# A change to a kernel

A Trainium2 kernel in raw Bass. Each change is traced through the code before it is run; then its result is given, and at the end why.

## The inputs

From the reference program:

~~~python
kernel_name = 'mk_early_fusion_d4_tok_img256_r4_21d20f'
~~~

The reference program's inputs, by name, type and shape:

~~~text
x: float32 [64, 64, 64, 3]
txt: float32 [64, 32, 64]
L0_tok_input_grid: float32 [64, 64, 2]
L0_tok_P_w: float32 [5, 32]
L0_tok_P_b: float32 [32]
L0_tok_spec_wr: float32 [4, 32, 32, 16, 16]
L0_tok_spec_wi: float32 [4, 32, 32, 16, 16]
L0_tok_conv_w: float32 [4, 32, 32, 3, 3]
L0_tok_conv_b: float32 [4, 32]
L0_tok_Q1_w: float32 [32, 32]
L0_tok_Q1_b: float32 [32]
L0_tok_Q2_w: float32 [32, 1]
L0_tok_Q2_b: float32 [1]
L0_attn_Wq: float32 [64, 512]
L0_attn_bq: float32 [512]
L0_attn_Wk: float32 [64, 512]
L0_attn_bk: float32 [512]
L0_attn_Wv: float32 [64, 512]
L0_attn_bv: float32 [512]
L0_attn_Wu: float32 [512, 64]
L0_attn_bu: float32 [64]
L0_ffn_gate_w: float32 [64, 16]
L0_ffn_gate_b: float32 [16]
L0_ffn_w1: float32 [16, 64, 128]
L0_ffn_b1: float32 [16, 128]
L0_ffn_w2: float32 [16, 128, 64]
L0_ffn_b2: float32 [16, 64]
L0_ffn_gamma: float32 [64]
L0_ffn_beta: float32 [64]
L1_attn_W_qk: float32 [2, 64, 64]
L1_attn_b_qk: float32 [2, 64]
L1_attn_W_v: float32 [64, 64]
L1_attn_b_v: float32 [64]
L1_attn_gamma: float32 [64]
L1_attn_beta: float32 [64]
L1_ffn_gate_w: float32 [64, 8]
L1_ffn_gate_b: float32 [8]
L1_ffn_w1: float32 [8, 64, 256]
L1_ffn_b1: float32 [8, 256]
L1_ffn_w2: float32 [8, 256, 64]
L1_ffn_b2: float32 [8, 64]
L2_attn_e: float32 [4, 512, 64]
L2_attn_p: float32 [512, 64]
L2_attn_ln_scale: float32 [64]
L2_attn_W_q: float32 [8, 64, 64]
L2_attn_W_k: float32 [8, 64, 64]
L2_attn_W_v: float32 [8, 64, 64]
L2_attn_W_o: float32 [64, 512]
L2_attn_gamma: float32 [1, 8, 1, 1]
L2_ffn_sW1: float32 [64, 64]
L2_ffn_sb1: float32 [64]
L2_ffn_sW2: float32 [64, 128]
L2_ffn_sb2: float32 [128]
L2_ffn_sW3: float32 [128, 64]
L2_ffn_sb3: float32 [64]
L2_ffn_eW1: float32 [4, 64, 128]
L2_ffn_eb1: float32 [4, 128]
L2_ffn_eW2: float32 [4, 128, 64]
L2_ffn_eb2: float32 [4, 64]
L2_ffn_eW3: float32 [4, 64, 64]
L2_ffn_eb3: float32 [4, 64]
L2_ffn_gW: float32 [64, 4]
L2_ffn_gb: float32 [4]
L3_attn_Wq: float32 [64, 64]
L3_attn_Wk: float32 [64, 64]
L3_attn_Wv: float32 [64, 64]
L3_attn_w_mlp: float32 [32]
L3_attn_b_mlp: float32 [1]
L3_ffn_Wq_pk: float32 [64, 512]
L3_ffn_pk_keys: float32 [2, 64, 8, 32]
L3_ffn_Wq: float32 [64, 512]
L3_ffn_keys_table: float32 [32768, 64]
L3_ffn_values_table: float32 [32768, 64]
L3_ffn_Wo: float32 [512, 64]
~~~

## The kernel

This version passes the check below. Parts that the changes do not touch are left out, as marked.

~~~python
import itertools
from contextlib import ExitStack
import concourse.bass as bass
from concourse import mybir
F32 = mybir.dt.float32
BF16 = mybir.dt.bfloat16
ALU = mybir.AluOpType
ACT = mybir.ActivationFunctionType
AX = mybir.AxisListType
T, S, E, G = 96, 64, 64, 4
NG = S // G
TG = T * G
# ... lines 13 to 19 left out
    def sem(self, name):
        self.sems.append(self.enter_context(self.nc.semaphore(name)))
        return self.sems[-1]
# ... lines 23 to 28 left out
            def _(sp):
                for s in self.sems:
                    sp.sem_clear(s)
# ... lines 32 to 35 left out
        def _(sp):
            for s in sems:
                sp.sem_inc(s, BASE)
class Link:
    def __init__(self, eng, sem, n, per, first=0):
        self.eng, self.sem, self.n, self.per, self.k, self.first = eng, sem, n, per, 0, first
# ... lines 42 to 53 left out
def over(x, n):
    return x.unsqueeze(2).to_broadcast([x.shape[0], x.shape[1], n])
# ... lines 56 to 60 left out
        self.xn = ctx.enter_context(nc.sbuf_tensor(f"{tag}_xn", [T, G, 128], F32))
        self.xt = ctx.enter_context(nc.sbuf_tensor(f"{tag}_xt", [E + 1, TG], F32))
# ... lines 63 to 66 left out
        self.xt_ready = ctx.sem(f"{tag}_xt_ready")
# ... lines 68 to 118 left out
def build_tokenizer(nc, d, H, gp_sems):
    NG, NB, PIX, LAYERS = 16, 8, 4096, 4
    ROWS, RING, AHEAD = 66, 4, 3
# ... lines 122 to 124 left out
        def sb(name, shape):
            return ctx.enter_context(nc.sbuf_tensor(f"ft_{name}", shape, F32))
        def ps(name):
            return ctx.enter_context(nc.psum_tensor(f"ft_{name}", [128, 512], F32))
        def sem(name):
            return ctx.sem(f"ft_{name}")
# ... lines 131 to 137 left out
        ident = sb("ident", [128, 128])
# ... lines 139 to 143 left out
        consts = [(ident, "ident"), (dft_w, "dft_w"), (dft_h, "dft_h"), (conv_0, "conv_0"), (lift_t, "lift_t"),
                  (conv_w, "conv_w"), (conv_b, "conv_b"), (q1_w, "q1_w"), (q1_b, "q1_b"), (q2_w, "q2_w"), (q2_b, "q2_b"),
                  (inv_h, "inv_h"), (inv_w, "inv_w")]
# ... lines 147 to 149 left out
        xt = sb("xt", [128, 2, 512])
# ... lines 151 to 159 left out
        tiles = [anew[:], zt[:].rearrange("p a b c -> p (a b c)")]
# ... lines 161 to 164 left out
        consts_in, txt_in, border_out, pad_zero = sem("consts_in"), sem("txt_in"), sem("border_out"), sem("pad_zero")
# ... lines 166 to 179 left out
        xt_done, xt_ready, line_done, line_ready = sem("xt_done"), sem("xt_ready"), sem("line_done"), sem("line_ready")
# ... lines 181 to 183 left out
        block = ctx.block()
# ... lines 185 to 714 left out
def build_attention(nc, d, H, tag, gauss):
    PER_CHUNK = 4 * G
    TURN, VALUE, PROJECT = (None, 2, 3) if gauss else (2, 3, 4)
    R, NORM_AT, DEV_AT = 3, (1, 3, 5, 6, 8), 7
    with Stage(nc) as ctx:
        def sb(name, shape, dtype=F32):
            return ctx.enter_context(nc.sbuf_tensor(f"{tag}_{name}", shape, dtype))
        def sem(name):
            return ctx.sem(f"{tag}_{name}")
# ... lines 724 to 726 left out
        ident = sb("ident", [128, 128])
        wqk, wv, wo = sb("wqk", [128, 8, 128]), sb("wv", [128, 512]), sb("wo", [128, 4, E])
        consts = [(ident, "ident"), (wqk, f"{tag}_wqk"), (wv, f"{tag}_wv"), (wo, f"{tag}_wo")]
# ... lines 730 to 737 left out
            top, ntop, sums = sb("top", [T, 2, 2, 4]), sb("ntop", [T, 2, 2, 4]), sb("sums", [T, R, 2, 4])
            consts += [(bqk, f"{tag}_bqk"), (bv, f"{tag}_bv"), (bu, f"{tag}_bu"), (mask, "mask_strict")]
        st, xc, sq = sb("st", [T, 4, PER_CHUNK]), sb("xc", [T, PER_CHUNK, E]), sb("xsq", [T, PER_CHUNK, E])
        xn = sb("xn", [T, 2, PER_CHUNK, E])
        xt = sb("xt", [128, 2, 2, T])
# ... lines 743 to 746 left out
        consts_in, cast, bias_done, bias_ready = sem("consts_in"), sem("cast"), sem("bias_done"), sem("bias_ready")
        chain_dve, chain_att = sem("chain_dve"), sem("chain_att")
        var_ready, std_ready, xn_ready, h_based = sem("var_ready"), sem("std_ready"), sem("xn_ready"), sem("h_based")
        turned, xt_ready = sem("turned"), sem("xt_ready")
# ... lines 751 to 754 left out
        block = ctx.block()
# ... lines 756 to 759 left out
        def _(sp):
            for dst, name in consts:
                sp.dma_start(dst[:], d[name]).then_inc(consts_in, 16)
        @block.tensor
        def _(pe):
# ... lines 765 to 799 left out
            def scores(i):
# ... lines 801 to 820 left out
                if gauss:
                    for h in range(HEADS):
                        rows, j = slice(64 * (h % 2), 64 * (h % 2) + 64), h // 2
# ... lines 824 to 834 left out
            def values(i):
# ... lines 836 to 839 left out
                for h in range(HEADS):
                    rows, j = slice(64 * (h % 2), 64 * (h % 2) + 64), h // 2
# ... lines 842 to 873 left out
        def _(act):
# ... lines 875 to 891 left out
            def exponent(i, b):
# ... lines 893 to 899 left out
                for j in range(4):
                    e = act.activation(p[:, i % R, b, T * j:T * j + T], SC[i % 2][0:T, b, T * j:T * j + T], ACT.Exp,
                                       bias=ntop[:, i % 2, b, j:j + 1], scale=0.125, accum_out=sums[:, i % R, b, j:j + 1])
# ... lines 903 to 924 left out
        def _(pool):
            pool.wait_ge(consts_in, 16 * len(consts))
            if gauss:
                pool.tensor_scalar(wqk[:], wqk[:], scale[:], None, ALU.mult)
                pool.tensor_scalar(wv[:], wv[:], scale[:], None, ALU.mult).then_inc(cast, 1)
                return
            pool.tensor_copy(ident16[:], ident[0:T, 0:T])
            pool.tensor_copy(mask16[:], mask[:]).then_inc(cast, 1)
            pool.wait_ge(bias_ready, 1)
            def base(c):
                h = H[:, PER_CHUNK * c:PER_CHUNK * (c + 1), :]
                pool.wait_ge(var_ready, c + 1)
                pool.tensor_tensor(h, h, bu[:].unsqueeze(1).to_broadcast([T, PER_CHUNK, E]), ALU.add).then_inc(h_based, 1)
            base(0)
            for i in range(S):
                pool.wait_ge(sum_ready, i + 1)
                now = p[:, i % R].rearrange("t b (h k) -> t (b h) k", h=4)
                pool.tensor_tensor(now, now, over(sums[:, i % R].rearrange("t b h -> t (b h)"), T), ALU.mult
                                   ).then_inc(p_ready, 1)
                if i % PER_CHUNK == DEV_AT and i + PER_CHUNK - DEV_AT < S:
                    base(i // PER_CHUNK + 1)
# ... lines 946 to 1020 left out
class Router:
    PAD, MARK = -1e30, -3e38
    def __init__(self, ctx, nc, tag, experts):
        def sb(name, shape):
            return ctx.enter_context(nc.sbuf_tensor(f"{tag}_{name}", shape, F32))
        def sem(name):
            return ctx.sem(f"{tag}_{name}")
# ... lines 1028 to 1088 left out
    def turned(self, act, n, bank, bf16=None):
# ... lines 1090 to 1093 left out
def build_routed_mlp(nc, d, H, tag, experts, capacity):
    X, FH, Q = experts, 16 // experts, 4
    PAIRS = X // 2
    if capacity is None:
        AHEAD, RING = 2, 3
# ... lines 1099 to 1102 left out
    else:
        AHEAD, RING = 2, 3
# ... lines 1105 to 1110 left out
    with Stage(nc) as ctx:
        def sb(name, shape):
            return ctx.enter_context(nc.sbuf_tensor(f"{tag}_{name}", shape, F32))
        def sem(name):
            return ctx.sem(f"{tag}_{name}")
        psum = [ctx.enter_context(nc.psum_tensor(f"{tag}_ps{k}", [128, 512], F32)) for k in range(4)]
        misc, fin, Y = psum[0], psum[1], psum[2:4]
        HB = [ctx.enter_context(nc.psum_tensor(f"{tag}_hb{k}", [128, 2, 512], F32)) for k in range(2)]
        scratch = nc.dram_tensor(f"{tag}_share_scratch", [NG, X, 4, T], F32).ap()
        ident, twice = sb("ident", [128, 128]), sb("twice", [128, E])
# ... lines 1121 to 1123 left out
        consts = [(ident, "ident"), (twice, "twice"), (gate, f"{tag}_gate"), (gate_b, f"{tag}_gate_b"),
                  (w1, f"{tag}_w1"), (b1, f"{tag}_b1"), (w2, f"{tag}_w2"), (b2, f"{tag}_b2")]
        st, xc, sq = sb("st", [T, 4, Q * G]), sb("xc", [T, Q * G, E]), sb("sq", [T, Q * G, E])
        xn = sb("xn", [T, 2, Q * G, E])
        xt = sb("xt", [128, RING, 2, T])
# ... lines 1129 to 1143 left out
            before, kept = sb("before", [T, G + 1, X]), sb("kept", [T, G, X])
# ... lines 1145 to 1147 left out
        consts_in, chain_dve, chain_pool = sem("consts_in"), sem("chain_dve"), sem("chain_pool")
        xn_ready, turned, xt_ready = sem("xn_ready"), sem("turned"), sem("xt_ready")
# ... lines 1150 to 1157 left out
        block = ctx.block()
# ... lines 1159 to 1161 left out
        def _(sp):
            for dst, name in consts:
                sp.dma_start(dst[:], d[name]).then_inc(consts_in, 16)
            for m in range(NG):
                u = m % RING
                sp.wait_ge(combt_ready, m + 1)
                for k in range(4):
                    sp.dma_start(scratch[m, :, k, :], combt[X * k:X * k + X, u, :]).then_inc(share_out, 16)
                sp.wait_ge(share_out, 64 * (m + 1))
                if m >= RING:
                    sp.wait_ge(part_ready, PAIRS * (m - RING + 1))
                for k in range(2):
                    src = scratch[m].rearrange("(p two) s t -> two p (s t)", two=2)[k:k + 1]
                    sp.dma_start(share[64 * k:64 * k + 64, u],
                                 src.to_broadcast([64, PAIRS, TG])).then_inc(share_in[u], 16)
# ... lines 1177 to 1255 left out
        def _(act):
            act.wait_ge(consts_in, 16 * len(consts))
            def front(m):
                u = m % RING
                act.wait_ge(turned, m + 1)
                act.activation(xt[:, u].rearrange("p j t -> p (j t)"), misc[:, 0:2 * T], ACT.Copy).then_inc(xt_ready, 1)
# ... lines 1262 to 1269 left out
                act.activation(combt[:, u, :], misc[0:4 * X, 0:T], ACT.Copy).then_inc(combt_ready, 1)
                yield
            def relu(n, q):
# ... lines 1273 to 1275 left out
                act.activation(hw[:, q % 4].rearrange("p (h t) -> p h t", h=2), HB[q % 2][:, :, 0:2 * T],
                               ACT.Relu, bias=b1[:, expert_block(q):expert_block(q) + 1]).then_inc(hw_ready, 1)
# ... lines 1278 to 1303 left out
        def _(pool):
            chain = Link(pool, chain_pool, 0, 0)
            def spread(c):
                h, now = H[:, Q * G * c:Q * G * (c + 1), :], y[:, c % RING]
                by_token = lambda v: v[:].unsqueeze(1).to_broadcast([T, Q * G, E])
                pool.wait_ge(y_ready, c + 1)
                chain(pool.tensor_tensor(now, now, by_token(gamma), ALU.mult))
                yield
                chain(pool.tensor_tensor(now, now, by_token(beta), ALU.add))
                yield
                pool.tensor_tensor(h, h, now, ALU.add).then_inc(h_ready, 1)
                yield
            pool.wait_ge(consts_in, 16 * len(consts))
            spreading = iter(())
            for n in range(NG):
                u = n % 2
                if capacity is None and n % Q == 0 and n >= 2 * Q:
                    spreading = spread(n // Q - 2)
                for p in range(1, PAIRS):
                    at = PAIRS * n + p
                    pool.wait_ge(part_ready, at + 1)
                    if p == 1 and n >= 2:
                        pool.wait_ge(fin_done, n - 1)
                    left = part[:, (at - 1) % 4] if p == 1 else acc[:, u]
                    if p > 1:
                        pool.wait_ge(added, (PAIRS - 1) * n + p - 1)
                    pool.tensor_tensor(acc[:, u], left, part[:, at % 4], ALU.add).then_inc(added, 1)
                    if p == PAIRS - 2:
                        next(spreading, None)
            if capacity is None:
                for c in range(NG // Q - 2, NG // Q):
                    for _ in spread(c):
                        pass
                pool.wait_ge(h_ready, NG // Q)
        @block.vector
        def _(dve):
# ... lines 1340 to 1344 left out
            dve.wait_ge(consts_in, 16 * len(consts))
# ... lines 1346 to 1356 left out
            def normalise(c):
# ... lines 1358 to 1360 left out
                dve.tensor_tensor(xn[:, c % 2], xc[:], over(st[:, 1], E), ALU.mult).then_inc(xn_ready, 1)
                dve.wait_ge(xn_ready, c + 1)
                yield
            def normalise2(c):
# ... lines 1365 to 1368 left out
                dve.tensor_tensor(now, xc2[:], over(st2[:, 1], E), ALU.mult).then_inc(y_ready, 1)
# ... lines 1370 to 1381 left out
            def front(m):
# ... lines 1383 to 1387 left out
                if capacity is None:
# ... lines 1389 to 1391 left out
                    dve.tensor_tensor(ex[:], val[:, :, 0:X], over(small[:, 0], X), ALU.subtract).then_inc(exp_in, 1)
# ... lines 1393 to 1401 left out
                else:
                    chain(dve.tensor_reduce(small[:, 0], val[:, :, 0:X], AX.X, ALU.max))
                    dve.tensor_tensor(ex[:], val[:, :, 0:X], over(small[:, 0], X), ALU.subtract).then_inc(exp_in, 1)
# ... lines 1405 to 1420 left out
                    pos = misc[0:T, 0:G * X].rearrange("t (s x) -> t s x", s=G)
# ... lines 1422 to 1434 left out
            def post(n):
# ... lines 1436 to 1438 left out
                if capacity is None:
                    if k == 0 and c >= RING:
                        dve.wait_ge(h_ready, c - RING + 1)
                    dve.tensor_tensor(y[:, c % RING, k:k + G], xn[:, c % 2, k:k + G], moe, ALU.add).then_inc(moe_read, 1)
# ... lines 1443 to 1497 left out
def build_mlp1(nc, d, H):
    tokens = S * T
    build_routed_mlp(nc, d, H, "f1", 8, -(-tokens * 5 // (4 * 8)))
def build_linear_attention(nc, d, H):
    BATCHES = ((0, 1), (1, 2), (2, 4), (4, 8), (8, 12), (12, 16))
    PARTS = ((0, 4), (4, 8), (8, 12), (12, 14), (14, 15), (15, 16))
# ... lines 1504 to 1507 left out
               12: (2, 2), 13: (2, 2), 14: (3, 4), 15: (4, 4)}
    NP, MOST = len(PARTS), 16
    with Stage(nc) as ctx:
        def sb(name, shape):
            return ctx.enter_context(nc.sbuf_tensor(f"l1_{name}", shape, F32))
        def sem(name):
# ... lines 1514 to 1526 stand in the diff
        total, mean, size, spread = (sb("total", [128, NP]), sb("mean", [128, NP]), sb("size", [128, NP]),
                                     sb("spread", [128, 2, NP]))
        bn = sb("bn", [128, 8])
        consts_in, chain_dve = sem("consts_in"), sem("chain_dve")
        var_ready, std_ready, xn_ready, turned, xt_ready = (
            sem("var_ready"), sem("std_ready"), sem("xn_ready"), sem("turned"), sem("xt_ready"))
# ... lines 1533 to 1542 stand in the diff
        def _(sp):
            for dst, name in consts:
                sp.dma_start(dst, d[name]).then_inc(consts_in, 16)
        @block.tensor
        def _(pe):
            def turn(n):
# ... lines 1549 to 1576 stand in the diff
                pe.wait_ge(v_ready, n + 1)
                if n >= 1:
                    pe.wait_ge(lam_read, n)
                for s in range(G):
                    mm = pe.matmul(LB[HI, (E + 1) * s:(E + 1) * s + E + 1], etok[:, n % 2, s, :], vtok[:, n % 2, s, :],
                                   start=True, stop=True, skip_group_check=True)
                mm.then_inc(lam_done, 1)
            def output(n):
                pe.wait_ge(scaled, next(p for p, (first, end) in enumerate(SCALED) if first <= n < end) + 1)
# ... lines 1586 to 1592 stand in the diff
            turn(0)
            keys_queries(0)
            values(0)
            turn(1)
            for i in range(NG):
# ... lines 1598 to 1605 left out
            pe.wait_ge(q_ready, NG)
            for n in range(NG):
                output(n)
        @block.scalar
        def _(act):
            def deviation(b):
                size_b = G * (BATCHES[b][1] - BATCHES[b][0])
                act.wait_ge(var_ready, b + 1)
# ... lines 1614 to 1623 stand in the diff
                               ACT.Copy).then_inc(v_ready, 1)
            def exponential(n):
                act.wait_ge(e_in, n + 1)
                act.activation(ek[:, n % 2], ek[:, n % 2], ACT.Exp).then_inc(e_out, 1)
            def copy_keys(n):
                act.wait_ge(e_turned, n + 1)
                act.activation(etok[:, n % 2], EB[0:T, 0:G * E].rearrange("p (s e) -> p s e", s=G),
                               ACT.Copy).then_inc(etok_ready, 1)
# ... lines 1632 to 1637 stand in the diff
            exponential(0)
            deviation(ROOT_AT[-1])
            for i in range(NG):
                if live(i + 1):
                    copy_queries(i + 1)
                copy_keys(i)
                if live(i + 2):
                    copy_turned(i + 2)
                if live(i + 1):
                    copy_values(i + 1)
                    exponential(i + 1)
                if i in ROOT_AT:
# ... lines 1650 to 1655 stand in the diff
            def normalise(b):
                first, end = G * BATCHES[b][0], G * BATCHES[b][1]
                m = end - first
                x, c, q = H[:, first:end, :], xc[:, 0:m], sq[:, 0:m]
# ... lines 1660 to 1662 left out
                chain(dve.tensor_tensor(c, x, over(st[:, 0, 0:m], E), ALU.subtract))
# ... lines 1664 to 1668 left out
                yield
                dve.wait_ge(std_ready, b + 1)
                chain(dve.reciprocal(st[:, 1, 0:m], st[:, 3, 0:m]))
                dve.tensor_tensor(xn[:, first:end, 0:E], c, over(st[:, 1, 0:m], E), ALU.mult).then_inc(xn_ready, 1)
                dve.wait_ge(xn_ready, b + 1)
                yield
            def below_top(n):
# ... lines 1676 to 1682 stand in the diff
                chain(dve.reciprocal(den[HI], sums[:, :, E]))
                dve.tensor_tensor(lam[HI, G * n:G * n + G, :], sums[:, :, 0:E], over(den[HI], E), ALU.mult
                                  ).then_inc(lam_read, 1)
# ... lines 1686 to 1691 stand in the diff
                chain(dve.tensor_scalar(mean[HI, p:p + 1], total[HI, p:p + 1], 1.0 / (E * (end - first)), None, ALU.mult))
                yield
                chain(dve.tensor_scalar(c, x, mean[HI, p:p + 1], None, ALU.subtract))
                yield
                chain(dve.tensor_tensor(c, c, c, ALU.mult))
# ... lines 1697 to 1703 stand in the diff
            for k in range(2):
# ... lines 1705 to 1710 stand in the diff
            running, parts = {}, {}
            for i in range(NG):
                if i >= 1:
                    divide(i - 1)
# ... lines 1715 to 1729 left out
            each = 1.0 / (S * E)
            chain(dve.tensor_reduce(bn[HI, 0:1], total[HI], AX.X, ALU.add))
            chain(dve.tensor_scalar(bn[HI, 0:1], bn[HI, 0:1], each, None, ALU.mult))
            chain(dve.tensor_scalar(mean[HI], mean[HI], bn[HI, 0:1], None, ALU.subtract))
            chain(dve.tensor_tensor(mean[HI], mean[HI], mean[HI], ALU.mult))
# ... lines 1735 to 1741 stand in the diff
            chain(dve.tensor_tensor(bn[HI, 6:7], bn[HI, 5:6], bn[HI, 0:1], ALU.mult))
            chain(dve.tensor_tensor(bn[HI, 7:8], beta[HI], bn[HI, 6:7], ALU.subtract))
            for first, end in SCALED:
                part = lam[HI, G * first:G * end, :].rearrange("p s e -> p (s e)")
                dve.tensor_scalar(part, part, bn[HI, 5:6], bn[HI, 7:8], ALU.mult, ALU.add).then_inc(scaled, 1)
            for n in range(NG):
                h = group_of(H, n)
                dve.wait_ge(o_done, n + 1)
                dve.tensor_tensor(h, h, OB[n % 2][0:T, 0:G * E].rearrange("p (s e) -> p s e", s=G), ALU.add).then_inc(h_done, 1)
# ... lines 1751 to 1753 left out
def build_mlp2(nc, d, H):
    X, Q = 4, 4
    PAD, MARK = -1e30, -3e38
    W = X + 8
    with Stage(nc) as ctx:
        def sb(name, shape):
            return ctx.enter_context(nc.sbuf_tensor(f"f2_{name}", shape, F32))
        def sem(name):
            return ctx.sem(f"f2_{name}")
        psum = [ctx.enter_context(nc.psum_tensor(f"f2_ps{k}", [128, 512], F32)) for k in range(8)]
        H1, H2, P, SH, misc, turn_bank = psum[0:2], psum[2], psum[3:5], psum[5], psum[6], psum[7]
        ident, gate, gate_b = sb("ident", [128, 128]), sb("gate", [E, X]), sb("gate_b", [T, X])
# ... lines 1766 to 1768 left out
        consts = [(ident, "ident"), (gate, "f2_gate"), (gate_b, "f2_gate_b"), (w1, "f2_w1"), (b1, "f2_b1"),
                  (w2p, "f2_w2p"), (w2s, "f2_w2s"), (b2, "f2_b2"), (w3p, "f2_w3p"), (w3s, "f2_w3s"), (b3, "f2_b3")]
        st, xc, sq = sb("st", [T, 4, Q * G]), sb("xc", [T, Q * G, E]), sb("sq", [T, Q * G, E])
        xn, xt = sb("xn", [T, 2, Q * G, 2, E]), sb("xt", [128, 2, TG])
# ... lines 1773 to 1778 left out
        consts_in, chain_dve = sem("consts_in"), sem("chain_dve")
        var_ready, std_ready, xn_ready, turned, xt_ready = (
            sem("var_ready"), sem("std_ready"), sem("xn_ready"), sem("turned"), sem("xt_ready"))
# ... lines 1782 to 1786 left out
        block = ctx.block()
# ... lines 1788 to 1790 left out
        def _(sp):
            for dst, name in consts:
                sp.dma_start(dst[:], d[name]).then_inc(consts_in, 16)
        @block.tensor
        def _(pe):
            def turn(m):
# ... lines 1797 to 1799 left out
                for s in range(G):
                    mm = pe.transpose(misc[:, T * s:T * s + T],
                                      xn[:, m // Q % 2, G * (m % Q) + s].rearrange("t i e -> t (i e)"), ident[0:T, 0:T])
                mm.then_inc(turned, 1)
            def logits(m):
                pe.wait_ge(xt_ready, m + 1)
                for s in range(G):
                    mm = pe.matmul(misc[0:T, TG + X * s:TG + X * s + X], xt[0:64, m % 2, T * s:T * s + T], gate[:],
                                   start=True, stop=True)
                mm.then_inc(logits_done, 1)
            def hidden(n, p):
                pe.wait_ge(xt_ready, n + 1)
                if n + p >= 1:
                    pe.wait_ge(r1_ready, 5 * n + 3 * p)
                for i in range(2):
                    rows = slice(64 * i, 64 * i + 64)
                    mm = pe.matmul(H1[i][:, 0:TG], w1[rows, 1 + p, :], xt[rows, n % 2, :], start=True, stop=True)
                mm.then_inc(h1_done, 1)
            def hidden_shared(n):
                pe.wait_ge(r1_ready, 5 * n + 1)
                pe.matmul(H1[0][0:64, 0:TG], w1[0:64, 0, 0:64], xt[0:64, n % 2, :], start=True, stop=True).then_inc(h1_done, 1)
# ... lines 1821 to 1852 left out
            def bias(n):
# ... lines 1854 to 1856 left out
            pe.wait_ge(consts_in, 16 * len(consts))
# ... lines 1858 to 1886 left out
        def _(act):
            def keep_turned(m):
                act.wait_ge(turned, m + 1)
                act.activation(xt[:, m % 2], misc[:, 0:TG], ACT.Copy).then_inc(xt_ready, 1)
# ... lines 1891 to 1893 left out
            def relu(n, p):
# ... lines 1895 to 1897 left out
                for i in range(2):
                    x = 2 * p + i
                    act.activation(r1[:, x], H1[i][:, 0:TG], ACT.Relu, bias=b1[:, x:x + 1]).then_inc(r1_ready, 1)
            def relu_shared(n):
# ... lines 1902 to 1904 left out
                act.activation(r1[0:64, 4], H1[0][0:64, 0:TG], ACT.Relu, bias=b1[0:64, 4:5]).then_inc(r1_ready, 1)
            def relu_second(n, k):
# ... lines 1907 to 1909 left out
                act.activation(r2[:, k], H2[:, 0:TG], ACT.Relu, bias=b2[:, k:k + 1]).then_inc(r2_ready, 1)
            def keep_shares(n):
# ... lines 1912 to 1914 left out
                act.activation(combt[:, n % 2], turn_bank[0:G * (X + 1), 0:T], ACT.Copy).then_inc(combt_ready, 1)
# ... lines 1916 to 1919 left out
            act.wait_ge(consts_in, 16 * len(consts))
# ... lines 1921 to 1943 left out
        def _(dve):
# ... lines 1945 to 1966 left out
            def scores(m):
# ... lines 1968 to 1971 left out
                dve.tensor_tensor(ex[:], src, gate_b[:].unsqueeze(1).to_broadcast([T, G, X]), ALU.add).then_inc(logits_read, 1)
                dve.wait_ge(logits_read, m + 1)
                chain(dve.tensor_reduce(small[:, 0], ex[:], AX.X, ALU.max))
                dve.tensor_tensor(ex[:], ex[:], over(small[:, 0], X), ALU.subtract).then_inc(exp_in, 1)
# ... lines 1976 to 1986 left out
            def choose():
# ... lines 1988 to 1993 left out
                dve.tensor_tensor(ex[:], val[:, :, 0:X], over(small[:, 0], X), ALU.subtract).then_inc(exp_in, 1)
            def shares(m):
# ... lines 1996 to 2001 left out
                dve.tensor_tensor(comb[:, m % 2, :, 0:X], ex[:], over(small[:, 1], X), ALU.mult).then_inc(comb_ready, 1)
            def weigh(n, p):
# ... lines 2004 to 2006 left out
                dve.tensor_tensor(tmp[:, p], P[p][0:T].rearrange("t (s i e) -> t s i e", s=G, i=2),
                                  comb[:, n % 2, :, 2 * p:2 * p + 2].unsqueeze(3).to_broadcast([T, G, 2, E]), ALU.mult).then_inc(prod_ready, 1)
# ... lines 2009 to 2023 left out
            dve.wait_ge(consts_in, 16 * len(consts))
# ... lines 2025 to 2048 left out
def build_diff_attention(nc, d, H):
    PAIRS, HALVES, KEYS = S // 2, 6, 16
    PER_CHUNK = 4 * G
    share = {x: [h for h in range(HALVES) if DIFF_OWNERS[h] == x] for x in "DA"}
    with Stage(nc) as ctx:
        def sb(name, shape):
            return ctx.enter_context(nc.sbuf_tensor(f"a3_{name}", shape, F32))
        def sem(name):
            return ctx.sem(f"a3_{name}")
        psum = [ctx.enter_context(nc.psum_tensor(f"a3_ps{k}", [128, 512], F32)) for k in range(8)]
        SC, TS, PT, O, F = psum[0:3], psum[3], psum[4], psum[5], psum[6:8]
        ident = sb("ident", [128, 128])
        wq, wk, wv = sb("wq", [128, 128]), sb("wk", [128, 128]), sb("wv", [128, 128])
        ws, wrep = sb("ws", [128, 8, 32]), sb("wrep", [128, 128])
        kmask, bm = sb("kmask", [128, T]), sb("bm", [128, 1])
        consts = [(ident, "ident"), (wq, "a3_wq"), (wk, "a3_wk"), (wv, "a3_wv"), (ws, "a3_ws"), (wrep, "a3_wrep"),
                  (kmask, "a3_kmask"), (bm, "a3_bm")]
        st, xc, sq = sb("st", [T, 4, PER_CHUNK]), sb("xc", [T, PER_CHUNK, E]), sb("sq", [T, PER_CHUNK, E])
        xn, xt = sb("xn", [T, 2, PER_CHUNK, E]), sb("xt", [128, 2, 2, T])
# ... lines 2068 to 2072 left out
        top = sb("top", [T, 2, 4])
        p, pt, sums = sb("p", [T, 2, 4, T]), sb("pt", [T, 2, 4, T]), sb("sums", [T, 4, 4])
        o = sb("o", [T, 2, 4, 32])
        consts_in, chain_dve, chain_top = sem("consts_in"), sem("chain_dve"), sem("chain_top")
        var_ready, std_ready, xn_ready = sem("var_ready"), sem("std_ready"), sem("xn_ready")
        turned, xt_ready, qk_done, qk_ready = sem("turned"), sem("xt_ready"), sem("qk_done"), sem("qk_ready")
# ... lines 2079 to 2084 left out
        block = ctx.block()
# ... lines 2086 to 2097 left out
        def _(sp):
            for dst, name in consts:
                sp.dma_start(dst[:], d[name]).then_inc(consts_in, 16)
        @block.tensor
        def _(pe):
# ... lines 2103 to 2134 left out
            def half(i, h):
                owner = DIFF_OWNERS[h]
                if h % 2 == 0:
                    take(f"s{h // 2}", scr_ready, 3 * i + h // 2 + 1)
                pe.wait_ge(far_ready[owner], len(share[owner]) * i + share[owner].index(h) + 1)
                r = h // 2
                for x in range(4):
                    kk = 4 * (h % 2) + x
                    for j in range(4):
                        mm = pe.matmul(SC[r][32 * j:32 * j + 32, 0:T], ws[:, kk, :],
                                       far[:, i % 2, h, 4 * x + j, :], start=(kk == 0), stop=(kk == 7),
                                       skip_group_check=True)
                mm.then_inc(half_done, 1)
# ... lines 2148 to 2186 left out
        def _(act):
# ... lines 2188 to 2201 left out
            def apart(i):
                for h in share["A"]:
                    free_half(act, i, h)
                    for k in range(KEYS):
                        key = KEYS * h + k
                        e = act.activation(far[:, i % 2, h, k, :], qk[:, i // 2 % 3, 0, i % 2], ACT.Relu,
                                           bias=nk[:, i // 2 % 3, i % 2, key:key + 1])
# ... lines 2209 to 2212 left out
            def keep_scores(i, r):
# ... lines 2214 to 2217 left out
                act.activation(scr[:, i % 2, r, :], SC[r][:, 0:T], ACT.Relu,
                               bias=kb[:, i // 2 % 3, i % 2, r:r + 1]).then_inc(scr_ready, 1)
            def exponent(i):
# ... lines 2221 to 2225 left out
                for c in range(4):
                    src = TS[0:T, 0:384].rearrange("t (r j x c) -> t c r x j", r=3, j=4, c=4)[:, c]
                    e = act.activation(p[:, i % 2, c, :].rearrange("t (r x j) -> t r x j", r=3, j=4), src, ACT.Exp,
                                       bias=top[:, i % 2, c:c + 1], accum_out=sums[:, i % 4, c:c + 1])
# ... lines 2230 to 2263 left out
        def _(pool):
            def add(i):
                pool.wait_ge(o_ready, i + 1)
                for k in range(2):
                    h = H[:, 2 * i + k, :].rearrange("t (x g) -> t g x", g=2)
                    e = pool.tensor_tensor(h, h, o[:, i % 2, 2 * k:2 * k + 2, :], ALU.add)
                e.then_inc(h_ready, 1)
            for i in range(PAIRS + 3):
                if live(i - 3):
                    add(i - 3)
            pool.wait_ge(h_ready, PAIRS)
# ... lines 2275 to 2354 left out
def build_product_keys(nc, d, H):
# ... lines 2356 to 2364 left out
    with Stage(nc) as ctx:
        def sb(name, shape, dtype=F32):
            return ctx.enter_context(nc.sbuf_tensor(f"pk_{name}", shape, dtype))
        def sem(name):
            return ctx.sem(f"pk_{name}")
# ... lines 2370 to 2372 left out
        Y = ctx.enter_context(nc.psum_tensor("pk_y", [128, 512], F32))
        rden_scratch = nc.dram_tensor("pk_rden_scratch", [NG, TG, HEADS], F32).ap()
        ident = sb("ident", [128, 128])
# ... lines 2376 to 2379 left out
        consts = [(ident, "ident"), (mask, "mask_causal"), (wpk, "pk_wpk"), (wq, "pk_wq"), (kbd, "pk_kbd"),
                  (wo, "pk_wo"), (selw, "pk_sel")]
        mean, std, rstd = sb("mean", [T, S]), sb("std", [T, S]), sb("rstd", [T, S])
        xn = sb("xn", [T, G, E])
        xt = sb("xt", [E, 4, TG])
# ... lines 2385 to 2401 left out
        top, ntop, sums = sb("top", [T, 2, 4]), sb("ntop", [T, 2, 4]), sb("sums", [T, 2, 4])
        consts_in, cast = sem("consts_in"), sem("cast")
        var_ready, std_ready, rstd_ready = sem("var_ready"), sem("std_ready"), sem("rstd_ready")
        link_dve, link_rank, link_att, link_pool = sem("link_dve"), sem("link_rank"), sem("link_att"), sem("link_pool")
        xn_ready, xt_done, xt_ready = sem("xn_ready"), sem("xt_done"), sem("xt_ready")
# ... lines 2407 to 2415 left out
        q_done, q_ready, kt_done, kt_ready = sem("q_done"), sem("q_ready"), sem("kt_done"), sem("kt_ready")
# ... lines 2417 to 2419 left out
        block = ctx.block()
# ... lines 2421 to 2424 left out
        def _(sp):
            for dst, name in consts:
                sp.dma_start(dst[:], d[name]).then_inc(consts_in, 16)
            def load(a):
                sp.dma_start(table[:, a % 2], d["pk_table"][a % HEADS]).then_inc(table_in[a % 2], 16)
            def move(a):
                u = a % 2
                sp.wait_ge(piece_ready, a + 1)
                for i in range(4):
                    for k in range(3):
                        sp.dma_start(stack[16 * k:16 * k + 16, u, 4 * i:4 * i + 4, :],
                                     piece[16 * i:16 * i + 16, u, k].unsqueeze(1).to_broadcast([16, 4, TG])
                                     ).then_inc(stack_in[u], 16)
                        sp.dma_start(stack[48 + 16 * k:48 + 16 * k + 16, u, i:STEPS:4, :],
                                     piece[64 + 16 * i:64 + 16 * i + 16, u, k].unsqueeze(1).to_broadcast([16, 4, TG])
                                     ).then_inc(stack_in[u], 16)
            def keep_rden(m, b):
                B = BLOCKS * m + b
                sp.wait_ge(rd_ready, B + 1)
                sp.dma_start(rden_scratch[m, 128 * b:128 * b + 128, :], rdb[:, B % 2]).then_inc(rd_out[B % 2], 16)
                if b == BLOCKS - 1:
                    for k in range(2):
                        sp.wait_ge(rd_out[k], 16 * ((B + 2 - k) // 2))
                    if m >= 2:
                        sp.wait_ge(kvn_ready, HEADS * (m - 1))
                    sp.dma_start(rden[:, m % 2], rden_scratch[m].rearrange("(s t) h -> t s h", t=T)).then_inc(rden_in, 16)
            load(0)
            load(1)
            for b in range(BLOCKS):
                keep_rden(0, b)
            move(0)
            move(1)
            keep_rden(1, 0)
            for n in range(NG):
                for hh in range(4):
                    for u in range(2):
                        a = HEADS * n + 2 * hh + u
                        if a + 2 < HEADS * NG:
                            sp.wait_ge(kv_step, STEPS * (a + 1))
                            load(a + 2)
                            move(a + 2)
                        if n + 1 < NG and (hh, u) in ((0, 0), (1, 1), (3, 0)):
                            b = ((0, 0), (1, 1), (3, 0)).index((hh, u))
                            if not in_front(n + 1, b):
                                keep_rden(n + 1, b)
# ... lines 2470 to 2702 left out
        def _(act):
# ... lines 2704 to 2725 left out
            def den(B):
# ... lines 2727 to 2742 left out
            def att_exp(k, b):
# ... lines 2744 to 2746 left out
                for j in range(4):
                    e = act.activation(p[:, b, j, :], (X, Y)[b][0:T, T * j:T * j + T], ACT.Exp,
                                       bias=ntop[:, b, j:j + 1], scale=0.125, accum_out=sums[:, b, j:j + 1])
# ... lines 2750 to 2822 left out
        def _(dve):
# ... lines 2824 to 2865 left out
            def ranks(m, b):
# ... lines 2867 to 2898 left out
                dve.tensor_tensor(c16[:], c16[:], over(thr[:, 3], TOP), ALU.subtract).then_inc(den_in, 1)
# ... lines 2900 to 2928 left out
            def att_top(k):
# ... lines 2930 to 2932 left out
                dve.tensor_scalar(ntop[:], top[:], -0.125, None, ALU.mult).then_inc(top_ready, 1)
# ... lines 2934 to 2979 left out
            dve.wait_ge(h_ready, S)
def early_fusion_kernel(nc, d, out):
    with ExitStack() as ctx:
        H = ctx.enter_context(nc.sbuf_tensor("H", [96, 64, 64], F32))
        gp_sems = [ctx.enter_context(nc.semaphore(f"ft_{name}")) for name in
# ... lines 2985 to 2991 left out
def store_tokens(nc, H, out):
    with ExitStack() as ctx:
        stored = ctx.enter_context(nc.semaphore("stored"))
        block = ctx.enter_context(nc.Block())
        @block.sync
        def _(sp):
            sp.dma_start(out.rearrange("s t e -> t s e"), H[:]).then_inc(stored, 16)
            sp.wait_ge(stored, 16)
# ... lines 3000 to 3002 left out
def constants(inputs):
# ... lines 3004 to 3010 left out
    whole = np.concatenate([grid, np.ones((1, 64, 64), f)])
# ... lines 3012 to 3020 left out
    x18[:, 0:9] = np.stack(shifted(x), axis=1).reshape(16, 4, 9, 66, 64).transpose(0, 2, 3, 1, 4)
    x18[:, 9:18] = np.stack(shifted(whole)).reshape(1, 9, 66, 1, 64)
    d["x54"] = np.stack([np.stack([x18[:, :, 8 * b + y:8 * b + y + 8] for b in range(8)], axis=2) for y in range(3)],
                        axis=1).reshape(16, 54, 8, 2048)
# ... lines 3025 to 3069 left out
    def with_bias(w, b):
        return np.concatenate([w, b.reshape(1, -1)], axis=0)
    def rows(x, n=96):
        return np.ascontiguousarray(np.broadcast_to(x, (n,) + x.shape))
# ... lines 3074 to 3076 left out
    twice_rows = lambda w: np.concatenate([w, w], axis=0)
    d["a0_wqk"] = twice_rows(np.concatenate([a["L0_attn_Wq"], a["L0_attn_Wk"]], axis=1)).reshape(128, 8, 128)
    d["a0_bqk"] = np.ascontiguousarray(np.concatenate([a["L0_attn_bq"], a["L0_attn_bk"]]).reshape(8, 128).transpose(1, 0))
    d["a0_wv"] = twice_rows(a["L0_attn_Wv"])
    d["a0_bv"] = np.repeat(np.ascontiguousarray(a["L0_attn_bv"].reshape(4, 128).transpose(1, 0))[:, :, None], 96, axis=2)
    d["a0_bv"][:, :, 0] = 0
    d["a0_wo"] = np.ascontiguousarray(a["L0_attn_Wu"].reshape(4, 128, 64).transpose(1, 0, 2))
    d["a0_bu"] = rows(a["L0_attn_bu"])
    d["upto"] = np.triu(np.ones((96, 96), f))
    d["ones"] = np.ones((96, 96), f)
    def routed(tag, gate_w, gate_b, w1, b1, w2, b2):
        x, _, fl = w1.shape
# ... lines 3089 to 3094 left out
        d[tag + "_gate_b"] = rows(gate_b)
        d[tag + "_w1"] = np.tile(w1.transpose(1, 0, 2).reshape(64, x * n, 128), (2, 1, 1))
        d[tag + "_b1"] = np.ascontiguousarray(b1.reshape(x * n, 128).transpose(1, 0))
        d[tag + "_w2"] = np.ascontiguousarray(w2.reshape(x * n, 128, 64).transpose(1, 0, 2))
    d["twice"] = np.tile(np.eye(64, dtype=f), (2, 1))
# ... lines 3100 to 3108 stand in the diff
    d["a2_wqk"] = twice_rows(np.concatenate([heads(a["L2_attn_W_q"]), heads(a["L2_attn_W_k"])], axis=1)).reshape(128, 8, 128)
    d["a2_wv"] = twice_rows(heads(a["L2_attn_W_v"]))
    d["a2_wo"] = np.ascontiguousarray(a["L2_attn_W_o"].transpose(1, 0).reshape(4, 128, 64).transpose(1, 0, 2))
    d["a2_scale"] = np.tile(a["L2_attn_ln_scale"], 2).reshape(128, 1)
    by_parity = a["L2_attn_gamma"].reshape(4, 2).transpose(1, 0)
    d["a2_gamma"] = rows(np.repeat(by_parity[:, :, None], 96, axis=2).reshape(2, 384))
    d["ones128"] = np.ones((128, 96), f)
    d["f2_gate"], d["f2_gate_b"] = a["L2_ffn_gW"], rows(a["L2_ffn_gb"])
# ... lines 3117 to 3131 left out
        both = np.zeros((2, 64, 2, 64), f)
# ... lines 3133 to 3148 left out
    d["a3_bm"] = rows(a["L3_attn_b_mlp"], 128)
    d["pk_wpk"] = a["L3_ffn_Wq_pk"].reshape(64, 4, 128)
    d["pk_wq"] = a["L3_ffn_Wq"].reshape(64, 4, 128)
    keys = a["L3_ffn_pk_keys"]
    kbd = np.zeros((4, 32, 4, 4, 64), f)
    for t in range(4):
        for k in range(4):
            kbd[k, :, t, k, :] = keys[t // 2, :, 4 * (t % 2) + k, :].transpose(1, 0)
# ... lines 3157 to 3165 left out
    both = np.concatenate([a["L3_ffn_keys_table"], a["L3_ffn_values_table"]], axis=1)
    both = both.reshape(8, 4, 16, 4, 2, 8, 128).transpose(0, 5, 2, 3, 1, 4, 6)
# ... lines 3168 to 3186 left out
~~~

## The check

Each version is built for the chip and then run in the instruction-level simulator with its race detector on. The run must end, and the outputs must be finite and agree with the reference within bounds. A version can fail by a data race, a semaphore race, a deadlock, NaN or inf, wrong values, a read of memory that it has not written, or a refusal by the build. The simulator fills memory that was never written with NaN and refuses most reads of bytes that still belong to an earlier tile.

## Change 1, to the kernel above

~~~diff
--- before.py
+++ after.py
@@ -1514,13 +1514,14 @@
             return ctx.sem(f"l1_{name}")
         psum = [ctx.enter_context(nc.psum_tensor(f"l1_ps{k}", [128, 512], F32)) for k in range(8)]
         misc, KQ, VB, EB, LB, OB = psum[0], psum[1:3], psum[3], psum[4], psum[5], psum[6:8]
-        ident, wkq, wv = sb("ident", [128, 128]), sb("wkq", [E + 1, 2 * E]), sb("wv", [E + 1, E])
+        ident, wkq, wv = sb("ident", [128, 128]), sb("wkq", [128, 2 * E]), sb("wv", [128, E])
+        bkq, bv = sb("bkq", [128, 1]), sb("bv", [128, E])
         gamma, beta = sb("gamma", [128, 1]), sb("beta", [128, 1])
         LO, HI = slice(0, E), slice(E, 2 * E)
-        consts = [(ident[:], "ident"), (wkq[:, LO], "l1_wk"), (wkq[:, HI], "l1_wq"), (wv[:], "l1_wv"),
+        consts = [(ident[:], "ident"), (wkq[:], "l1_wkq"), (wv[:], "l1_wv"), (bkq[:], "l1_bkq"), (bv[:], "l1_bv"),
                   (gamma[HI], "l1_gamma"), (beta[HI], "l1_beta")]
         st, xc, sq = sb("st", [T, 4, MOST]), sb("xc", [T, MOST, E]), sb("sq", [T, MOST, E])
-        xn, xt = sb("xn", [T, S, E + 1]), sb("xt", [E + 1, 2, TG])
+        xn, xt = sb("xn", [T, S, E]), sb("xt", [128, 2, 2, T])
         ek, etok, vtok = sb("ek", [E, 2, G, T]), sb("etok", [T, 2, G, E]), sb("vtok", [T, 2, G, E + 1])
         top, den = sb("top", [E, G]), sb("den", [128, G])
         qall, lam, dev = sb("qall", [128, NG, TG]), sb("lam", [128, S, E]), sb("dev", [128, MOST, E])
@@ -1533,10 +1534,15 @@
         kq_done, q_ready, v_done, v_ready = sem("kq_done"), sem("q_ready"), sem("v_done"), sem("v_ready")
         e_in, e_out, e_turned, etok_ready = sem("e_in"), sem("e_out"), sem("e_turned"), sem("etok_ready")
         lam_done, lam_read = sem("lam_done"), sem("lam_read")
+        lam_ready = sem("lam_ready")
         bvar_ready, bstd_ready, scaled, o_done, h_done = (
             sem("bvar_ready"), sem("bstd_ready"), sem("scaled"), sem("o_done"), sem("h_done"))
         block = ctx.block()
         live = lambda n: 0 <= n < NG
+        def half(s):
+            return slice(E * (s % 2), E * (s % 2) + E)
+        def place(s):
+            return 2 * (s % 2) + s // 2
         def batch_of(n):
             return next(b for b, (first, end) in enumerate(BATCHES) if first <= n < end)
         @block.sync
@@ -1549,28 +1555,32 @@
                 pe.wait_ge(xn_ready, batch_of(n) + 1)
                 if n >= 1:
                     pe.wait_ge(xt_ready, n)
-                for s in range(G):
-                    mm = pe.transpose(misc[0:E + 1, T * s:T * s + T], xn[:, G * n + s, :], ident[0:T, 0:T])
+                for j in range(2):
+                    mm = pe.transpose(misc[:, T * j:T * j + T],
+                                      xn[:, G * n + 2 * j:G * n + 2 * j + 2, :].rearrange("t s e -> t (s e)"), ident[0:T, 0:T])
                 mm.then_inc(turned, 1)
             def keys_queries(n):
                 pe.wait_ge(xt_ready, n + 1)
                 if n >= 2:
                     pe.wait_ge(e_in, n - 1)
                     pe.wait_ge(q_ready, n - 1)
-                pe.matmul(KQ[n % 2][:, 0:TG], wkq[:], xt[:, n % 2, :], start=True, stop=True).then_inc(kq_done, 1)
+                for h in range(2):
+                    mm = pe.matmul(KQ[n % 2][:, 2 * T * h:2 * T * h + 2 * T], wkq[half(h), :],
+                                   xt[half(h), n % 2].rearrange("p j t -> p (j t)"), start=True, stop=True)
+                mm.then_inc(kq_done, 1)
             def values(n):
                 pe.wait_ge(xt_ready, n + 1)
                 if n >= 1:
                     pe.wait_ge(v_ready, n)
                 for s in range(G):
-                    mm = pe.matmul(VB[0:T, E * s:E * s + E], xt[:, n % 2, T * s:T * s + T], wv[:], start=True, stop=True)
+                    mm = pe.matmul(VB[0:T, E * s:E * s + E], xt[half(s), n % 2, s // 2, :], wv[half(s), :], start=True, stop=True)
                 mm.then_inc(v_done, 1)
             def turn_keys(n):
                 pe.wait_ge(e_out, n + 1)
                 if n >= 1:
                     pe.wait_ge(etok_ready, n)
                 for s in range(G):
-                    mm = pe.transpose(EB[0:T, E * s:E * s + E], ek[:, n % 2, s, :], ident[0:E, 0:E])
+                    mm = pe.transpose(EB[0:T, E * s:E * s + E], ek[:, n % 2, place(s), :], ident[0:E, 0:E])
                 mm.then_inc(e_turned, 1)
             def contexts(n):
                 pe.wait_ge(etok_ready, n + 1)
@@ -1586,7 +1596,7 @@
                 if n >= 2:
                     pe.wait_ge(h_done, n - 1)
                 for s in range(G):
-                    mm = pe.matmul(OB[n % 2][0:T, E * s:E * s + E], qall[HI, n, T * s:T * s + T], lam[HI, G * n + s, :],
+                    mm = pe.matmul(OB[n % 2][0:T, E * s:E * s + E], qall[HI, n, T * place(s):T * place(s) + T], lam[HI, G * n + s, :],
                                    start=True, stop=True)
                 mm.then_inc(o_done, 1)
             pe.wait_ge(consts_in, 16 * len(consts))
@@ -1614,10 +1624,10 @@
                 act.activation(st[:, 3, 0:size_b], st[:, 2, 0:size_b], ACT.Sqrt).then_inc(std_ready, 1)
             def copy_turned(n):
                 act.wait_ge(turned, n + 1)
-                act.activation(xt[:, n % 2, :], misc[0:E + 1, 0:TG], ACT.Copy).then_inc(xt_ready, 1)
+                act.activation(xt[:, n % 2].rearrange("p j t -> p (j t)"), misc[:, 0:2 * T], ACT.Copy).then_inc(xt_ready, 1)
             def copy_queries(n):
                 act.wait_ge(kq_done, n + 1)
-                act.activation(qall[HI, n, :], KQ[n % 2][HI, 0:TG], ACT.Copy).then_inc(q_ready, 1)
+                act.activation(qall[HI, n, :], KQ[n % 2][HI, 0:TG], ACT.Identity, bias=bkq[HI, 0:1]).then_inc(q_ready, 1)
             def copy_values(n):
                 act.wait_ge(v_done, n + 1)
                 act.activation(vtok[:, n % 2, :, 0:E], VB[0:T, 0:G * E].rearrange("p (s e) -> p s e", s=G),
@@ -1632,6 +1642,7 @@
             deviation(0)
             copy_turned(0)
             deviation(1)
+            act.wait_ge(consts_in, 16 * len(consts))
             copy_queries(0)
             copy_values(0)
             copy_turned(1)
@@ -1650,6 +1661,13 @@
                     deviation(ROOT_AT[i])
             act.wait_ge(bvar_ready, 1)
             act.activation(bn[HI, 3:4], bn[HI, 2:3], ACT.Sqrt).then_inc(bstd_ready, 1)
+        @block.gpsimd
+        def _(pool):
+            pool.wait_ge(consts_in, 16 * len(consts))
+            for n in range(NG):
+                now = lam[HI, G * n:G * n + G, :]
+                pool.wait_ge(lam_read, n + 1)
+                pool.tensor_tensor(now, now, bv[HI].unsqueeze(1).to_broadcast([E, G, E]), ALU.add).then_inc(lam_ready, 1)
         @block.vector
         def _(dve):
             chain = Link(dve, chain_dve, 0, 0)
@@ -1676,7 +1694,9 @@
                 keys = KQ[n % 2][LO, 0:TG].rearrange("p (s t) -> p s t", s=G)
                 dve.wait_ge(kq_done, n + 1)
                 chain(dve.tensor_reduce(top[:], keys, AX.X, ALU.max))
-                dve.tensor_tensor(ek[:, n % 2], keys, over(top[:], T), ALU.subtract).then_inc(e_in, 1)
+                chain(dve.tensor_scalar(top[:], top[:], bkq[LO, 0:1], None, ALU.add))
+                dve.scalar_tensor_tensor(ek[:, n % 2], keys, bkq[LO, 0:1], over(top[:], T), ALU.add, ALU.subtract
+                                         ).then_inc(e_in, 1)
             def divide(n):
                 dve.wait_ge(lam_done, n + 1)
                 sums = LB[HI, 0:G * (E + 1)].rearrange("p (s e) -> p s e", s=G)
@@ -1686,6 +1706,7 @@
                 dve.wait_ge(lam_read, n + 1)
             def part_moments(p):
                 first, end = G * PARTS[p][0], G * PARTS[p][1]
+                dve.wait_ge(lam_ready, PARTS[p][1])
                 x = lam[HI, first:end, :].rearrange("p s e -> p (s e)")
                 c = dev[HI, 0:end - first, :].rearrange("p s e -> p (s e)")
                 chain(dve.tensor_reduce(total[HI, p:p + 1], x, AX.X, ALU.add))
@@ -1697,7 +1718,6 @@
                 yield
                 chain(dve.tensor_reduce(spread[HI, 0, p:p + 1], c, AX.X, ALU.add))
                 yield
-            chain(dve.memset(xn[:, :, E:E + 1], 1.0))
             for b in (0, 1):
                 for _ in normalise(b):
                     pass
@@ -1705,6 +1725,7 @@
                 chain(dve.memset(vtok[:, k, :, E:E + 1], 1.0))
             for p, (first, end) in enumerate(PARTS):
                 chain(dve.memset(size[HI, p:p + 1], float(G * E * (end - first))))
+            dve.wait_ge(consts_in, 16 * len(consts))
             below_top(0)
             for _ in normalise(2):
                 pass
@@ -1735,7 +1756,6 @@
             chain(dve.tensor_tensor(spread[HI, 1], mean[HI], size[HI], ALU.mult))
             chain(dve.tensor_reduce(bn[HI, 1:2], spread[HI].rearrange("p k n -> p (k n)"), AX.X, ALU.add))
             dve.tensor_scalar(bn[HI, 2:3], bn[HI, 1:2], each, EPS, ALU.mult, ALU.add).then_inc(bvar_ready, 1)
-            dve.wait_ge(consts_in, 16 * len(consts))
             dve.wait_ge(bstd_ready, 1)
             chain(dve.reciprocal(bn[HI, 4:5], bn[HI, 3:4]))
             chain(dve.tensor_tensor(bn[HI, 5:6], bn[HI, 4:5], gamma[HI], ALU.mult))
@@ -3100,9 +3120,9 @@
     routed("f0", *[a["L0_ffn_" + k] for k in ("gate_w", "gate_b", "w1", "b1", "w2", "b2")])
     d["f0_gamma"], d["f0_beta"] = rows(a["L0_ffn_gamma"]), rows(a["L0_ffn_beta"])
     routed("f1", *[a["L1_ffn_" + k] for k in ("gate_w", "gate_b", "w1", "b1", "w2", "b2")])
-    d["l1_wq"] = with_bias(a["L1_attn_W_qk"][0], a["L1_attn_b_qk"][0])
-    d["l1_wk"] = with_bias(a["L1_attn_W_qk"][1], a["L1_attn_b_qk"][1])
-    d["l1_wv"] = with_bias(a["L1_attn_W_v"], a["L1_attn_b_v"])
+    d["l1_wkq"] = twice_rows(np.concatenate([a["L1_attn_W_qk"][1], a["L1_attn_W_qk"][0]], axis=1))
+    d["l1_bkq"] = np.concatenate([a["L1_attn_b_qk"][1].reshape(64, 1), a["L1_attn_b_qk"][0].reshape(64, 1)], axis=0)
+    d["l1_wv"], d["l1_bv"] = twice_rows(a["L1_attn_W_v"]), rows(a["L1_attn_b_v"], 128)
     d["l1_gamma"] = a["L1_attn_gamma"].reshape(64, 1)
     d["l1_beta"] = a["L1_attn_beta"].reshape(64, 1)
     heads = lambda w: np.ascontiguousarray(w.transpose(1, 0, 2)).reshape(64, 512)
~~~

### Trace

1. Diff in order.
 - Tiles: `wkq` and `wv` grow to 128 rows. `bkq` and `bv` are new. `xn` loses its ones column. `xt` becomes `[128, 2, 2, T]`.
 - New: semaphore `lam_ready`, helpers `half` and `place`.
 - PE: `turn` makes two pair transposes into `misc`. `keys_queries` makes two matmuls into `KQ[n % 2]`. `values` uses `xt[half(s)]` into `VB`. `turn_keys` and `output` index by `place(s)`.
 - Scalar: whole-height copy of `misc`, an Identity with bias `bkq[HI]`, a wait on `consts_in`.
 - Pool: a new block adds `bv` to `lam` and raises `lam_ready`.
 - Vector: bias in `below_top`, a wait in `part_moments`, the memset of `xn` removed, the `consts_in` wait moved earlier.
 - Host: `l1_wkq`, `l1_bkq`, `l1_wv`, `l1_bv`.

2. Do the tile names and shapes match the host arrays? `l1_wkq` is twice_rows of [64,128], so [128,128]. `l1_wv` is [128,64]. `l1_bkq` is [128,1], with the key bias in rows 0–63 and the query bias in 64–127. `l1_bv` is [128,64]. The consts list names all four, and `consts_in` counts `len(consts)`, which is 7 both before and after. Sizes agree.

3. Transposes: for n=0, j=0, the input `xn[:, 0:2, :]` is [96,128], and its output `misc[:, 0:96]` is 128 rows. Slot 0 lands in rows 0–63 and slot 1 in rows 64–127. For j=1, slots 2 and 3 land in columns 96–191. The copy reads `misc[:, 0:2 * T]`, 192 columns, into `xt[:, n % 2]`, 2×96. Slot s is therefore at `half(s)`, j = s//2, which is what `values` reads. The ones column is no longer read anywhere in the new lines, so dropping its memset loses no needed write.

4. Column order: `keys_queries` writes half h at columns 192h, with j·96 inside. Slots 0,1,2,3 sit at 0, 192, 96, 288. `place` gives 0,2,1,3, times 96: the same. `below_top` works in place order for both `keys` and `top`, `turn_keys` picks `ek[:, n % 2, place(s), :]`, and `output` picks `qall` at `T * place(s)`. `etok` and `vtok` are in slot order. No slot is mixed up.

5. How do the two `keys_queries` matmuls meet in PSUM? For n=0, h=0 takes `wkq[0:64, :]` and `xt[0:64, 0]`, row tile 0, and writes `KQ[0][:, 0:192]`. For h=1, it takes `wkq[64:128, :]` and `xt[64:128, 0]`, row tile 64, and writes `KQ[0][:, 192:384]`. `KQ` entries are `[128, 512]` F32, which is one 2 KiB bank. Both matmuls write all four quadrants of that bank.
 No wait stands between them; only the second carries the increment, `mm.then_inc(kq_done, 1)`.
 The Trainium skill's PSUM page says different row tiles may not access one PSUM bank at the same time, that software must synchronise them, and that two such writes raise `PSUM_COLLISION` at four or more fp32 columns. Here each writes 192. Disjoint columns do not help, because the rule is by bank × quadrant.

6. Does queue order close step 5? The skill's TensorE page says matmuls complete in program order, but also that different row groups run concurrently, with starts about 4 ns apart. A 192-column fp32 stream lasts far longer than that, so the writes overlap. Completion order does not keep the two out of one bank. The old line was one matmul with K=65 over `xt[:, n % 2, :]`, so only one row tile was in play; this overlap is new.

7. `values` has the same form, four times per group: s=0 uses rows 0–63 into `VB[0:T, 0:64]`, s=1 rows 64–127 into `VB[0:T, 64:128]`, then s=2 on rows 0–63 and s=3 on rows 64–127. All are in bank psum[3], partitions 0–95, with no wait in between. Each trip n=0..15 repeats it.

8. Does the printed passing code do otherwise where halves are used? In `hidden` of build_mlp2, `for i in range(2)` with `rows = slice(64 * i, 64 * i + 64)` writes `H1[i]`, a separate bank per half. In the routed MLP, `HB` is `[128, 2, 512]`, though the relu reads only `HB[q % 2][:, :, 0:2 * T]`; 2×192 columns would fit one bank, yet two are used. That layout fits a bank per row tile. The matmul lines for `HB` are left out, so this is only supporting evidence.

9. Accumulation bits: the second `start=True` clears bits over the bank, not data, and nothing accumulates there. In order, the values would be right.

10. Biases: `below_top` computes (k+b)−(max+b). `top` is chained before its reader, and the pointer scalar, PSUM in0 and SBUF in1 start on partition 0, with only one PSUM tensor input. The query bias is taken from `bkq[HI, 0:1]`, on the partitions of its input. Adding `bv` after normalisation equals adding it to every value, since the weights sum to one.

11. `lam_ready`: Pool waits `lam_read` n+1, adds, and increments: 1..16. `part_moments` waits 4, 8, 12, 14, 15, 16. DVE raises `lam_read` in `divide` and Pool needs nothing later from DVE, so no cycle arises if a part starts after its last `divide`; those calls are partly in lines left out. `output` waits on `scaled`, downstream of all parts. Pool touches SBUF only, and its groups are disjoint from the next `divide`.

12. Constants: `act.wait_ge(consts_in, ...)` precedes `copy_queries(0)`, the DVE wait precedes `below_top(0)`, Pool waits first. `bkq`, `bv`, `gamma` and `beta` are landed before their reads.

13. `xt` reuse: `copy_turned(i + 2)` overwrites `xt[i % 2]`. Scalar has by then passed `copy_queries(i)` and `copy_values(i)`, whose waits on `kq_done` and `v_done` cover the PE readers of group i.

14. Weighing: layout, biases, semaphores and constants close. What stays open is the pair of row tiles writing `KQ[0]` with nothing between them, met at `keys_queries(0)` on every schedule and again in `values(0)`. The forecast is a PSUM bank conflict between unordered matmuls; the remaining doubt is whether the simulator's detector watches row tiles of one engine.

Verdict before the run: it fails with a data race (chance of passing: 33 in 100).

### Result

The version failed with a data race.

~~~text
PsumBankConflict: PSUM bank conflict (core 0): PE WRITE(l1_ps1) and the earlier PE WRITE(l1_ps1) both use PSUM bank 1, partitions 0-31, and nothing orders them: the earlier instruction is PE instruction #16784 and engine PE is only synchronized with PE instructions through #16783. PSUM collision: two Tensor Engine matmuls from different row tiles (stationary operands at SBUF partitions 0 and 64, tiling mode 64x128) write the same PSUM bank quadrant (partitions 0-127 and 0-127) without ordering. The PE array runs different row tiles of one tiling mode concurrently; on trn2 this is NRT error 1004 (PSUM_COLLISION) at 4 or more fp32 columns per matmul and silently wrong sums at 1-2 columns.
Prior Instruction I-40713 :  PE Matmult wait:S[l1_xt_ready]>=1 out=[dt.float32@l1_ps1_set:[[512, 128], [1, 192]]] in=[dt.float32@l1_xt_set:[[384, 64], [1, 192]], dt.float32@l1_wkq_set:[[128, 64], [1, 128]]] start_tensor_calc=True stop_tensor_calc=True tile_size=(64, 128) tile_position=(0, 0) 
Current Instruction I-40714 :  PE Matmult out=[dt.float32@l1_ps1_set+192:[[512, 128], [1, 192]]] in=[dt.float32@l1_xt_set+24576:[[384, 64], [1, 192]], dt.float32@l1_wkq_set+8192:[[128, 64], [1, 128]]] start_tensor_calc=True stop_tensor_calc=True tile_size=(64, 128) tile_position=(64, 0)  update:S[l1_kq_done]++1
~~~

## Trying a fix

Step 5 found it: I-40713 at tile_position (0, 0) and I-40714 at (64, 0) both write l1_ps1, `KQ[0]`, with no wait. Step 7's `values` has the same slip. All eight banks are taken, so each change of row half needs a completion wait on PE.

~~~diff
--- before.py
+++ after.py
@@ -1536,4 +1536,5 @@
         lam_done, lam_read = sem("lam_done"), sem("lam_read")
         lam_ready = sem("lam_ready")
+        kq_half, v_half = sem("kq_half"), sem("v_half")
         bvar_ready, bstd_ready, scaled, o_done, h_done = (
             sem("bvar_ready"), sem("bstd_ready"), sem("scaled"), sem("o_done"), sem("h_done"))
@@ -1566,14 +1567,19 @@
                     pe.wait_ge(q_ready, n - 1)
                 for h in range(2):
+                    if h == 1:
+                        pe.wait_ge(kq_half, n + 1)
                     mm = pe.matmul(KQ[n % 2][:, 2 * T * h:2 * T * h + 2 * T], wkq[half(h), :],
                                    xt[half(h), n % 2].rearrange("p j t -> p (j t)"), start=True, stop=True)
-                mm.then_inc(kq_done, 1)
+                    mm.then_inc(kq_half if h == 0 else kq_done, 1)
             def values(n):
                 pe.wait_ge(xt_ready, n + 1)
                 if n >= 1:
                     pe.wait_ge(v_ready, n)
-                for s in range(G):
-                    mm = pe.matmul(VB[0:T, E * s:E * s + E], xt[half(s), n % 2, s // 2, :], wv[half(s), :], start=True, stop=True)
-                mm.then_inc(v_done, 1)
+                for h in range(2):
+                    if h == 1:
+                        pe.wait_ge(v_half, n + 1)
+                    for s in (h, h + 2):
+                        mm = pe.matmul(VB[0:T, E * s:E * s + E], xt[half(s), n % 2, s // 2, :], wv[half(s), :], start=True, stop=True)
+                    mm.then_inc(v_half if h == 0 else v_done, 1)
             def turn_keys(n):
                 pe.wait_ge(e_out, n + 1)
~~~

Each bank now sees row tile 0 finish before row tile 64 starts. In `values` slots 0 and 2 run first, then 1 and 3, at unchanged columns. Each new semaphore gets one increment per group, so `n + 1` is exact, and PE waits only for its own earlier matmul. Bank reuse keeps its reader waits. The risks are two more semaphores and a second fault in the Pool and Vector hand-over, whose lines are partly left out; both look small. Chance of passing: 88 in 100.

The patched version passed the check.

The run confirms that the patched version passes the check; it was not run on a chip. The patch cures the fault in `KQ` and gives up the overlap of the two row tiles. The hunk for `values` was not tested alone. "so each change of row half needs a completion wait on PE" is too strong: `KQ` has two banks, which could take one half each if the reads were changed to match and the reader waits were tightened.

## Why change 1 failed

The rule that decides the case is in both the message and the Trainium skill's PSUM page: matmuls from different row tiles of one tiling mode may not write one PSUM bank quadrant without ordering. Before the change a single K=65 matmul per group wrote the `KQ` bank, so only one row tile was in play.

A chip would be harmed: by the skill page and the message, 192 columns per matmul is past the four at which error 1004 is raised.

The trace in hindsight. The forecast was right. Step 5 decided it, with the right pair, bank and column counts; step 6 showed why program order does not save it.

Step 2 is false at "which is 7 both before and after": the old list held six entries (`ident`, two slices of `wkq`, `wv`, `gamma`, `beta`) and the new one holds seven. The waits use `len(consts)`, so nothing followed from it.

Step 7's second conflict, in `VB`, was never reported by a run, since the first run stopped at `KQ`. The patched version orders both places, so its pass does not show that `VB` alone would have failed.

The doubt in step 14, whether the detector watches row tiles of one engine, is settled: it does. Step 8 said the `HB` matmul lines were left out and used them only as support; step 11 rested partly on left-out `divide` calls.

To carry over. When matmuls of one tiling mode take their operands from different row tiles, as with operands starting at partitions 0 and 64, check that their outputs share no PSUM bank quadrant, or that a wait or an explicit drain stands between the two; disjoint columns of one bank quadrant are not enough.
